# A change to a kernel

A Trainium2 kernel in Tile. Each change is traced through the code before it is run; then its result is given, and at the end why.

## The inputs

From the reference program:

~~~python
kernel_name = 'mk_gnn_resnorm_d4_gnn_r16_a76f2f'
~~~

The reference program's inputs, by name, type and shape:

~~~text
x: float32 [6250, 256]
src: int32 [100000]
dst: int32 [100000]
edge_attr_128: float32 [100000, 128]
edge_weight: float32 [100000]
L0_gnn_W: float32 [256, 256]
L0_gnn_b: float32 [256]
L1_gnn_W1: float32 [256, 256]
L1_gnn_b1: float32 [256]
L1_gnn_W2: float32 [256, 256]
L1_gnn_b2: float32 [256]
L1_gnn_eps: float32 []
L1_gnn_gamma: float32 [256]
L1_gnn_beta: float32 [256]
L2_gnn_eps: float32 [1]
L2_gnn_W1: float32 [256, 256]
L2_gnn_b1: float32 [256]
L2_gnn_g1: float32 [256]
L2_gnn_be1: float32 [256]
L2_gnn_W2: float32 [256, 256]
L2_gnn_b2: float32 [256]
L2_gnn_g2: float32 [256]
L2_gnn_be2: float32 [256]
L3_gnn_w_W: float32 [256, 256]
L3_gnn_w_b: float32 [256]
L3_gnn_ew_W: float32 [128, 256]
L3_gnn_ew_b: float32 [256]
L3_gnn_a_W: float32 [768, 1]
L3_gnn_a_b: float32 [1]
~~~

## The kernel

This version passes the check below. Parts that the changes do not touch are left out, as marked.

~~~python
import math
import concourse.bass as bass
import concourse.tile as tile
from concourse import mybir
from concourse.masks import make_identity
FT = mybir.dt.float32
I32 = mybir.dt.int32
AF = mybir.ActivationFunctionType
OP = mybir.AluOpType
AX = mybir.AxisListType
DVE = mybir.EngineType.DVE
PSUM = bass.MemoryType.PSUM
DRAM = bass.MemoryType.DRAM
P = 128
N = 6250
D = 256
DK = D // P
E = 100000
DE = 128
NB = -(-N // P)
EC = E // P
ET = E - P * EC
NCOL = EC + 1
REG = 16
T = -(-((E + 127 * NB) // P) // REG) * REG
# ... lines 26 to 33 left out
F16 = mybir.dt.float16
I16 = mybir.dt.int16
GT = -(-E // (P * P))
GF = E // (P * P)
STRETCHES = [(0, NCOL, 0, 17)]
S_TILES = sum(n for _, _, _, n in STRETCHES)
TS = NB * S_TILES
S_ROWS = -(-(S_TILES * P * NB + E) // P)
# ... lines 42 to 48 left out
    for c0, c1, t0, n in STRETCHES:
        lo, hi = [], []
# ... lines 51 to 64 left out
WINDOWS = [_windows(min(P, N - b * P)) for b in range(NB)]
W_MAX = max(hi - lo for w in WINDOWS for lo, hi in w)
# ... lines 67 to 69 left out
D_FIRST = [sum(D_TILES[:b]) for b in range(NB)]
D_ROOM = [E] * H1 + [P * t for t in D_TILES[H1:]]
TD = sum(D_TILES)
D_PAD = P * max(D_TILES)
W0 = 2 * D
# ... lines 75 to 80 stand in the diff
    return min(P, N - b * P)
def make_consts(k):
    nc, c = k.nc, k.const
    k.ident = c.tile([P, P], FT, name="ident")
    make_identity(nc, k.ident)
    k.iota_row = c.tile([P, P], FT, name="iota_row")
    nc.gpsimd.iota(k.iota_row, pattern=[[1, P]], base=0, channel_multiplier=0,
                   allow_small_or_imprecise_dtypes=True)
    k.iota_p = c.tile([P, 1], FT, name="iota_p")
    nc.gpsimd.iota(k.iota_p, pattern=[[0, 1]], base=0, channel_multiplier=1,
# ... lines 91 to 112 left out
def place(k, pool, key, addr, bt_row):
# ... lines 114 to 116 left out
    hi = pool.tile([P, NCOL], FT, name="hi")
    nc.vector.tensor_copy(hi, hi_i)
    cnt = pool.tile([P, NB], FT, name="cnt")
    for b in range(NB):
        oh = pool.tile([P, NCOL], FT, name="oh", bufs=2)
        nc.vector.tensor_scalar(oh, hi, float(b), None, op0=OP.is_equal, op1=OP.add,
                                accum_out=cnt[:, b:b + 1])
    before = k.psum.tile([P, NB], FT, name="ps_a")
    nc.tensor.matmul(before, k.upper, cnt, start=True, stop=True)
    total = k.psum.tile([P, NB], FT, name="ps_b")
    nc.tensor.matmul(total, k.ones, cnt, start=True, stop=True)
# ... lines 128 to 134 left out
    first = pool.tile([P, NB], FT, name="first")
# ... lines 136 to 144 left out
    for c0 in range(0, TCH, 4):
        cs = range(c0, min(c0 + 4, TCH))
        pt = k.psum.tile([1, len(cs) * P], FT, name="ps_a")
# ... lines 148 to 150 left out
    pos = pool.tile([P, NCOL], FT, name="pos")
# ... lines 152 to 154 left out
        nc.vector.tensor_scalar(oh, hi, float(b), None, op0=OP.is_equal)
        rank = pool.tile([P, NCOL], FT, name="rank", bufs=2)
# ... lines 157 to 163 left out
    nc.vector.scalar_tensor_tensor(addr, pos_i, float(T), hi_i, op0=OP.mult, op1=OP.add)
# ... lines 165 to 187 left out
        for c0 in range(0, cols, 4):
            n = min(4, cols - c0)
            w_all = (n - 1) * P + n_e
            pa = k.psum.tile([P, 4 * P], FT, name="ps_a")
# ... lines 192 to 198 left out
                pz = k.psum.tile([P, 4 * P], FT, name="ps_b")
# ... lines 200 to 212 left out
    for c0 in range(0, EC, step):
        n = min(step, EC - c0)
        at = pool.tile([P, step, DE], FT, name="at", bufs=3)
        nc.sync.dma_start(at[:, :n, :], full[:, c0:c0 + n, :])
        chunk(at, P, n, out[:, c0:c0 + n])
    at = pool.tile([P, step, DE], FT, name="at", bufs=3)
# ... lines 219 to 221 left out
    _, v = k.nc.values_load_multi_w_load_instructions(
        bt_row[0:1, t0:t0 + REG], engines=[DVE], min_val=0, max_val=NB - 1,
        skip_runtime_bounds_check_because=IN_RANGE)
    return v
def aggregate(k, table, width, idx, loc, scale, bt_row, prepare=None):
    nc = k.nc
    nc.vector.memset(k.acc, 0.0)
    with k.tc.tile_pool(name="gather", bufs=1) as pool:
        for t0 in range(0, T, REG):
# ... lines 231 to 259 left out
    pt = k.psum.tile([P, DK, P], FT, name="ps_a")
# ... lines 261 to 270 left out
def store_block(k, table, b, src, width=D):
# ... lines 272 to 278 left out
    for b0 in range(0, NB, GRP):
# ... lines 280 to 290 left out
        ph = k.psum.tile([P, D], FT, name="ps_b")
# ... lines 292 to 305 left out
    b1 = column(k, pool, a["L1_gnn_b1"], DK, "b1")
# ... lines 307 to 310 left out
    for b0, n in groups():
# ... lines 312 to 319 left out
            py = k.psum.tile([P, GRP * P], FT, name="ps_b")
# ... lines 321 to 324 left out
            pr = k.psum.tile([P, D], FT, name="ps_b")
# ... lines 326 to 352 left out
    b1, g1, be1, b2, g2, be2 = (column(k, pool, a[f"L2_gnn_{n}"], DK, f"c_{n}")
                                for n in ("b1", "g1", "be1", "b2", "g2", "be2"))
# ... lines 355 to 361 left out
            py = k.psum.tile([P, GRP * P], FT, name="ps_b")
# ... lines 363 to 372 left out
    for c, (b0, n) in enumerate(groups()):
# ... lines 374 to 381 left out
    for c, (b0, n) in enumerate(groups()):
        linear(c, b0, n, w2, normed(b0, n, scale, shift), b2, st[1])
    scale, shift = batchnorm(k, pool, st[1], g2, be2, "2")
    for b0, n in groups():
# ... lines 386 to 388 left out
            pt = k.psum.tile([P, DK, P], FT, name="ps_a")
# ... lines 390 to 395 left out
    for b0, n in groups():
        pb = k.psum.tile([P, GRP * P], FT, name="ps_a")
# ... lines 398 to 412 left out
        ph = k.psum.tile([P, D], FT, name="ps_b")
# ... lines 414 to 425 left out
    pt = k.psum.tile([NB, P], FT, name="ps_a")
# ... lines 427 to 439 left out
    for t0 in range(0, T, REG):
# ... lines 441 to 450 left out
            pl = k.psum.tile([P, 4 * P], FT, name="ps_a")
            pe = k.psum.tile([P, 4 * P], FT, name="ps_b")
# ... lines 453 to 479 left out
def load_columns(k, pool, vec, dt, name, pad, shift=0):
# ... lines 481 to 483 left out
    rows = n // P
    nc.vector.memset(t[:, GF, :], pad)
    nc.sync.dma_start(t[:, :GF, :], vec[shift:shift + GF * P * P].rearrange("(g c p) -> c g p", c=P, p=P))
    at = shift + GF * P * P
    nc.sync.dma_start(t[:rows, GF, :], vec[at:at + rows * P].rearrange("(c p) -> c p", p=P))
    nc.sync.dma_start(t[rows:rows + 1, GF, :n - rows * P], vec[at + rows * P:E].rearrange("(o p) -> o p", o=1))
    return t
def to_columns(k, psum, dst, src):
    for g0 in range(0, GT, 4):
        n = min(4, GT - g0)
        pt = psum.tile([P, 4 * P], FT, name="ps_a")
        for i in range(n):
            k.nc.tensor.transpose(pt[:, i * P:(i + 1) * P], src[:, g0 + i, :], k.ident)
        w = min(n * P, NCOL - g0 * P)
        k.nc.scalar.copy(dst[:, g0 * P:g0 * P + w], pt[:, :w])
# ... lines 499 to 505 stand in the diff
        self.pick = pool.tile([P, rows + NB - 1], F16, name="pick")
        nc.gpsimd.memset(self.pick, 0.0)
        nc.gpsimd.memset(self.pick[:, NB - 1:NB], 1.0)
        nc.gpsimd.memset(self.pick[:, NB - 1 + lo0:NB + lo0], 1.0)
        self.before = pool.tile([P, P], F16, name="before")
        nc.vector.tensor_scalar(self.before, k.iota_row, k.iota_p, None, op0=OP.is_gt)
        self.spread = spread = pool.tile([P, NB], F16, name="spread")
        nc.vector.memset(spread, 0.0)
        nc.vector.tensor_scalar(spread[:NB, :], k.iota_row[:NB, :NB], k.iota_p[:NB, :], float(P),
                                op0=OP.is_equal, op1=OP.mult)
        self.first = first = pool.tile([P, 1], FT, name="first")
        nc.vector.tensor_scalar(first, k.iota_p, -float(lo0), None, op0=OP.add)
        nc.vector.tensor_scalar(spread[lo0:rows, :], k.iota_row[lo0:rows, :NB], first[lo0:rows, :],
                                None, op0=OP.is_equal)
        nc.vector.tensor_scalar(first[:lo0, :], k.iota_p[:lo0, :], float(S_TILES * P), None, op0=OP.mult)
        nc.vector.tensor_scalar(first[lo0:, :], first[lo0:, :], float(S_TILES * P), None, op0=OP.mult)
        self.ones = pool.tile([P, 1], FT, name="ones_c")
        nc.gpsimd.memset(self.ones, 1.0)
        self.two = pool.tile([P, NCOL], F16, name="two")
        nc.gpsimd.memset(self.two, 0.0)
        self.pos = pool.tile([P, NCOL], FT, name="pos")
        nc.gpsimd.memset(self.pos, 0.0)
        self.upto = pool.tile([P, NCOL], FT, name="upto")
        self.base = pool.tile([P, NCOL], I32, name="base")
        self.high = pool.tile([P, NCOL], I32, name="high")
    def hot(self, dst, b, lo, hi):
# ... lines 532 to 538 stand in the diff
                nc.tensor.matmul(cnt[:rows, :hi - lo], self.pick[:, NB - 1 - b:NB - 1 - b + rows], oh[:, b, lo:hi],
                                 start=(b == 0), stop=(b == NB - 1))
    def bases(self):
        nc, lo0, rows, upto, base, two = self.k.nc, self.LO, self.ROWS, self.upto, self.base, self.two
        for c0, c1, t0, n in STRETCHES:
            for lo, hi in ((c0, min(c1, 512)), (max(c0, 512), c1)):
                if lo < hi:
                    cnt = self.cnt[lo // 512][:rows, lo % 512:lo % 512 + hi - lo]
                    nc.vector.tensor_tensor_scan(upto[:rows, lo:hi], self.ones[:rows, :].to_broadcast([rows, hi - lo]), cnt,
                                                 0.0 if lo == c0 else upto[:rows, lo - 1:lo],
                                                 op0=OP.mult, op1=OP.add)
                    nc.vector.scalar_tensor_tensor(base[:rows, lo:hi], upto[:rows, lo:hi], self.first[:rows, :], cnt,
                                                   op0=OP.add, op1=OP.subtract)
            if t0:
                nc.vector.tensor_single_scalar(base[:rows, c0:c1], base[:rows, c0:c1], t0 * P, op=OP.add)
        nc.vector.tensor_single_scalar(base[:NB, :], base[:NB, :], 7, op=OP.arith_shift_right)
        nc.vector.tensor_single_scalar(base[lo0:rows, :], base[lo0:rows, :], P - 1, op=OP.bitwise_and)
        nc.vector.tensor_copy(two[:NB, :], base[:NB, :])
        nc.vector.tensor_copy(two[lo0:rows, :], base[lo0:rows, :])
# ... lines 558 to 564 stand in the diff
        nc.vector.copy_predicated(self.pos[:, lo:hi], oh.bitcast(I16), rk)
    def rows(self, part):
        nc = self.k.nc
        lo, hi = self.PARTS[part]
        base, high = self.base[:, lo:hi], self.high[:, lo:hi]
        nc.vector.tensor_copy(base, self.pos[:, lo:hi])
        nc.vector.tensor_single_scalar(high, base, 7, op=OP.arith_shift_right)
        nc.vector.tensor_single_scalar(base, base, P - 1, op=OP.bitwise_and)
        nc.vector.scalar_tensor_tensor(self.addr[:, lo:hi], base, float(S_ROWS), high, op0=OP.mult, op1=OP.add)
    def too_many(self):
        nc, full = self.k.nc, self.pool.tile([NB, len(STRETCHES)], FT, name="full")
        for i, (c0, c1, t0, n) in enumerate(STRETCHES):
            nc.vector.tensor_single_scalar(full[:, i:i + 1], self.upto[:NB, c1 - 1:c1], float(n * P), op=OP.is_gt)
        nc.vector.tensor_reduce(self.over, full, AX.X, OP.add)
class Scores:
    STEP = 12
    def __init__(self, k, pool, psum, attr, ew_w, ew_b, a_w, out, ready):
        self.k, self.pool, self.psum, self.attr, self.out, self.ready = k, pool, psum, attr, out, ready
        nc, v = k.nc, k.nc.vector
        self.w = pool.tile([P, D + 1], FT, name="ew_w")
        nc.sync.dma_start(self.w[:, :D], ew_w)
        self.a = bcast_row(k, pool, a_w[2 * D:3 * D, :], D, "a3")
        self.b = pool.tile([3, D + 1], BF16, name="ew_b8")
        with k.tc.tile_pool(name="score_in", bufs=1) as tmp:
            b = tmp.tile([P, D + 1], FT, name="ew_b")
            nc.sync.dma_start(b[:, :D], bass.AP(tensor=ew_b.tensor, offset=ew_b.offset, ap=[[0, P], [1, D]]))
            for t in (self.w, b):
                scr = tmp.tile([P, D], FT, name="a_scr")
                v.scalar_tensor_tensor(scr, t[:, :D], SLOPE, self.a, op0=OP.mult, op1=OP.mult,
                                       accum_out=t[:, D:D + 1])
            v.tensor_scalar(self.a, self.a, 1.0 - SLOPE, None, op0=OP.mult)
            here = tmp.tile([3, 3], FT, name="ew_here")
            v.tensor_scalar(here, k.iota_row[:3, :3], k.iota_p[:3, :], None, op0=OP.is_equal)
            part = tmp.tile([3, D + 1], BF16, name="ew_part")
            v.memset(self.b, 0.0)
            for i in range(3):
                v.tensor_copy(part, b[:3, :])
                if i < 2:
                    v.tensor_sub(b[:3, :], b[:3, :], part)
# ... lines 604 to 610 stand in the diff
            return
        at = self.at[c] = self.pool.tile([P, self.STEP, DE], FT, name="at", bufs=2)
        if c < EC:
            n = min(self.STEP, EC - c)
            self.k.nc.sync.dma_start(at[:, :n, :],
                                     self.attr[c * P:(c + n) * P, :].rearrange("(c p) d -> p c d", p=P))
        else:
            self.k.nc.sync.dma_start(at[:ET, 0, :], self.attr[P * EC:E, :])
    def turn(self, pool, i):
        c0, n, n_e = self.units[i]
        at, off = (self.at[EC], 0) if c0 == EC else (self.at[c0 // self.STEP * self.STEP], c0 % self.STEP)
        w_all = (n - 1) * P + n_e
        pa = self.psum.tile([P, 4 * P], FT, name="ps_a")
        for j in range(n):
            self.k.nc.tensor.transpose(pa[:, j * P:j * P + n_e], at[:n_e, off + j, :], self.k.ident[:n_e, :n_e])
        a_t = self.a_t[i] = pool.tile([P, 4 * P], FT, name="a_t", bufs=3)
        self.k.nc.scalar.copy(a_t[:, :w_all], pa[:, :w_all])
    def score(self, pool, i):
        nc = self.k.nc
        c0, n, n_e = self.units[i]
# ... lines 631 to 657 stand in the diff
        self.begun = False
    def columns(self, c0, c1):
        nc, tc = self.k.nc, self.k.tc
        for c in range(c0, c1):
            n = P if c < EC else ET
            s = nc.gpsimd.indirect_dma_start(
                out=self.table, out_offset=bass.IndirectOffsetOnAxis(ap=self.addr[:n, c:c + 1], axis=0),
                in_=self.rec[:n, c, :], in_offset=None)
# ... lines 666 to 669 left out
def halves(k, hi, lo, x):
    k.nc.scalar.copy(hi.bitcast(F32R), x)
    k.nc.vector.tensor_sub(lo.bitcast(F32R), x, hi)
def load_block(k, pool, table, b, name="xb", bufs=3):
# ... lines 674 to 691 left out
def one_hots(k, dst, loc, op=OP.is_equal):
# ... lines 693 to 702 left out
    def count(d0):
        d1_ = d0 + d1_n
        spans = [[(max(lo, d0), min(hi, d1_)) for lo, hi in w if lo < d1_ and hi > d0] for w in WINDOWS]
        return max(map(len, spans)), max(sum(hi - lo for lo, hi in s) for s in spans)
# ... lines 707 to 710 left out
    return max(n for n, _ in every), max(n for _, n in every)
class Pairs:
    def __init__(self, k, pool, b, d0, d1, loc, rel):
        self.b, self.d0, self.d1 = b, d0, d1
        self.tiles = [t for t in range(S_TILES) if WINDOWS[b][t][0] < d1 and WINDOWS[b][t][1] > d0]
        self.spans = {t: (max(WINDOWS[b][t][0], d0), min(WINDOWS[b][t][1], d1)) for t in self.tiles}
        t0, n = self.tiles[0], len(self.tiles)
        assert self.tiles == list(range(t0, t0 + n))
        self.t0 = t0
        s = b * S_TILES
        os_max, od_max = most_pairs(d0, d1)
        self.s = pool.tile([P, os_max, P], BF16, name="os", bufs=2)
        one_hots(k, self.s[:, :n, :], loc[:, s + t0:s + t0 + n])
        self.d = pool.tile([P, od_max * P], BF16, name="od", bufs=2)
        self.at, o = {}, 0
        for t, (lo, hi) in self.spans.items():
            w = WINDOWS[b][t][0]
            k.nc.vector.tensor_scalar(self.d[:, o * P:(o + hi - lo) * P], k.iota16[:, (lo - w) * P:(hi - w) * P],
                                      rel[:, s + t:s + t + 1], None, op0=OP.is_equal)
            self.at[t] = o
            o += hi - lo
# ... lines 732 to 748 left out
    def __init__(self, b, h):
        self.n = near_tiles(b, h)
        self.spans = WINDOWS[b][:self.n]
        self.at, o = [], 0
        for lo, hi in self.spans:
            self.at.append(o - lo)
            o += hi - lo
        self.pairs = o
        blocks = range(max(hi for lo, hi in self.spans))
        assert all(self.of(d) for d in blocks)
        self.quads = [blocks[i:i + 4] for i in range(0, len(blocks), 4)]
    def of(self, d):
        return [t for t, (lo, hi) in enumerate(self.spans) if lo <= d < hi]
def by_source(k, pool, psum, hot, h, table, width, idx, loc, rel, load, finish, scale=None):
    nc = k.nc
    near = [Near(b, h) for b in range(NB)]
    units = [(b, q) for b in range(NB) for q in range(len(near[b].quads))]
# ... lines 766 to 772 left out
        for t, (lo, hi) in enumerate(v.spans):
# ... lines 774 to 797 left out
    def build(i):
        b, q = units[i]
        v = near[b]
        if q == 0:
            load(b)
            if b + 1 < NB:
                open_block(b + 1)
        od, by_s = sides[b]
        pa = psum.tile([P, 4 * P], FT, name="ps_q", bufs=2 if exact else 5)
        n = len(v.quads[q])
        for j, d in enumerate(v.quads[q]):
            steps = [(t, x) for t in v.of(d) for x in by_s]
            for m, (t, x) in enumerate(steps):
                o = (v.at[t] + d) * P
                nc.tensor.matmul(pa[:, j * P:(j + 1) * P], od[:, o:o + P], x[:, t, :], start=(m == 0),
                                 stop=(m == len(steps) - 1))
        a = pool.tile([P, 4, P], FT if exact else F32R, name="a_hi", bufs=4)
        nc.scalar.copy(a[:, :n, :].rearrange("p j s -> p (j s)"), pa[:, :n * P])
        return a
# ... lines 817 to 821 left out
    def use(i, a):
        b, q = units[i]
        v = near[b]
        if q == 0:
            sums[b] = psum.tile([P, D], FT, name="ps_g", bufs=2)
        ps, m, n_q = sums[b], S_TILES - v.n, len(v.quads)
        if later:
            later.pop(0)()
        for j in range(q * m // n_q, (q + 1) * m // n_q):
            g = pool.tile([P, width], FT, name="g", bufs=16 if exact else 8)
            col = b * S_TILES + v.n + j
            gather(k, g, table, idx[:, col:col + 1])
            product(ps, far[b][j], g, j == 0, False)
        ds = v.quads[q]
        for j, d in enumerate(ds):
            product(ps, a[:, j, :], hot(d), False, q == n_q - 1 and j == len(ds) - 1)
        if q == n_q - 1:
            later.extend(finish(b, ps))
            del sides[b], far[b], sums[b]
# ... lines 841 to 850 left out
    def load(b):
        made[b, "x"] = load_block(k, pool, a["x"], b)
# ... lines 853 to 869 left out
    b1 = column(k, pool, a["L1_gnn_b1"], DK, "b1")
# ... lines 871 to 875 left out
        def __init__(self, b0, n):
            self.b0, self.n, self.x = b0, n, {}
            self.z_t = pool.tile([P, DK, GRP * P], FT, name="z_t", bufs=2)
# ... lines 879 to 887 left out
                py = k.psum.tile([P, GRP * P], FT, name="ps_b")
# ... lines 889 to 892 left out
                pr = k.psum.tile([P, D], FT, name="ps_b")
# ... lines 894 to 904 left out
        for b0 in range(H1, NB, GRP):
# ... lines 906 to 924 left out
    ones, done, sums = {}, [0], {}
    def open_step(i):
        d0, b = steps[i]
        ones[i] = Pairs(k, pool, b, d0, d0 + 4, loc, rel)
    open_step(0)
    def build(i):
        if i + 1 < len(steps):
            open_step(i + 1)
        d0, b = steps[i]
        p = ones.pop(i)
        pa = psum.tile([P, 4 * P], FT, name="ps_q", bufs=2)
        for m, t in enumerate(p.tiles):
            lo, hi = p.spans[t]
            new = next((d for d in range(lo, hi) if p.of(d)[0] == t), hi)
            for d, e in ((lo, new), (new, hi)):
                if d < e:
                    nc.tensor.matmul(pa[:, (d - d0) * P:(e - d0) * P], p.by_source(t), p.by_target(t, d, e - d),
                                     start=(m == 0), stop=(m == len(p.tiles) - 1 and e == hi))
        at = pool.tile([P, 4, P], F32R, name="a_hi", bufs=3)
        nc.scalar.copy(at.rearrange("p j s -> p (j s)"), pa)
        return at
    def use(i, at):
        d0, b = steps[i]
        if b == 0:
            sums[0] = psum.tile([P, 4, D], FT, name="ps_acc", bufs=1)
        for j in range(4):
            n = rows_of(b)
            sum_halves(k, sums[0][:, j, :], at[:n, j, :], rows_at(b)[:n, :], start=(b == 0 and j % 2 == 0),
                       stop=(b == NB - 1 and j % 2 == 1))
        want = (i + 1) * n_far // len(steps)
        while done[0] < want:
            next(far, None)
            done[0] += 1
        if b == NB - 1:
            g = Group(d0, 4)
            for j in range(4):
                g.add(j, sums[0][:, j, :])
            g.finish()
    stages(len(steps), 1, build, use)
    for _ in far:
        pass
def direct_l2(k, pool, a, hot, idx, loc, rel, scale, x_in, out_rows, out_x, si):
# ... lines 967 to 969 left out
    b1, g1, be1, b2, g2, be2 = (column(k, pool, a[f"L2_gnn_{n}"], DK, f"c_{n}")
                                for n in ("b1", "g1", "be1", "b2", "g2", "be2"))
# ... lines 972 to 978 left out
            py = k.psum.tile([P, GRP * P], FT, name="ps_b")
# ... lines 980 to 989 left out
    with (
        k.tc.tile_pool(name="d2s", bufs=1) as s2,
        k.tc.tile_pool(name="d2s_ps", bufs=2, space=PSUM) as psum,
    ):
        k.psum = psum
        h_t, x_of = {}, {}
        def load(b):
            x_of[b] = load_block(k, s2, x_in, b)
# ... lines 998 to 1011 left out
    with (
        k.tc.tile_pool(name="d2t", bufs=1) as pool2,
        k.tc.tile_pool(name="d2t_ps", bufs=2, space=PSUM) as psum,
    ):
        k.psum = psum
        rows = AttentionRows(k, pool2, psum, a, out_rows, out_x, si)
# ... lines 1018 to 1027 left out
            def load(b):
                made[b, "x"] = load_block(k, pool2, x_in, b, bufs=4)
# ... lines 1030 to 1035 left out
                pt = psum.tile([P, DK, P], FT, name="ps_a", bufs=2)
# ... lines 1037 to 1057 left out
    def __init__(self, k, pool, psum, a, table, out_x, si):
        self.k, self.pool, self.psum, self.table, self.si = k, pool, psum, table, si
        self.w = weight(k, pool, a["L3_gnn_w_W"], D, D, "w3")
        self.bias = pool.tile([1, D], FT, name="b3")
        v = a["L3_gnn_w_b"]
        k.nc.sync.dma_start(self.bias, bass.AP(tensor=v.tensor, offset=v.offset, ap=[[0, 1], [1, D]]))
        self.one = pool.tile([1, P], FT, name="one3")
        k.nc.gpsimd.memset(self.one, 1.0)
        self.a1 = bcast_row(k, pool, a["L3_gnn_a_W"], D, "a1")
        self.a2 = bcast_row(k, pool, a["L3_gnn_a_W"][D:2 * D, :], D, "a2")
        self.ab = bcast_row(k, pool, a["L3_gnn_a_b"], 1, "ab")
        self.x_t = {}
# ... lines 1070 to 1078 left out
        nc.tensor.matmul(z, self.one, self.bias, start=True, stop=False)
# ... lines 1080 to 1095 left out
    for t0 in range(0, TS, P):
# ... lines 1097 to 1102 left out
def direct_l3(k, pool, psum, table, out, idx, loc, te, si, node_row, x_in, also):
# ... lines 1104 to 1120 left out
        own = made[b, "own"] = pool.tile([P, n, P], BF16, name="own", bufs=2)
# ... lines 1122 to 1127 left out
        for t0 in range(0, n, 4):
            w = min(4, n - t0)
            pe = psum.tile([P, 4 * P], FT, name="ps_a", bufs=5)
# ... lines 1131 to 1151 left out
    def weights(b):
# ... lines 1153 to 1157 left out
        own = made.pop((b, "own"))
# ... lines 1159 to 1161 left out
    def sums(b):
        g, s = made.pop((b, "g")), made.pop((b, "s"))
        ps = made[b, "sum"] = psum.tile([P, D + 1], FT, name="ps_g", bufs=2)
# ... lines 1165 to 1168 left out
    def means(b):
        ps = made.pop((b, "sum"))
# ... lines 1171 to 1184 left out
    with k.tc.manual_schedule():
        for i in range(-1, NB + 3):
            for step, lag in steps:
                if 0 <= i - lag < NB:
                    step(i - lag)
            if i == 4:
                also()
def read_records(k, pool, rec):
    r = pool.tile([P, TS, 4], FT, name="rec_in")
# ... lines 1194 to 1199 stand in the diff
    v = lambda x: x.rearrange("p (b t) -> p b t", t=S_TILES)
    for i, (b0, b1) in enumerate(((0, NB - 1), (NB - 1, NB))):
        nc.vector.tensor_tensor(v(wrong)[:, b0:b1, :], v(rel)[:, b0:b1, :],
                                width[:, i, :].unsqueeze(1).to_broadcast([P, b1 - b0, S_TILES]), op=OP.is_ge)
    below = pool.tile([P, TS], FT, name="below")
# ... lines 1205 to 1217 stand in the diff
    rec = dram.tile([P * S_ROWS, 4], FT, name="rec")
    ends = [dram.tile([E + D_PAD], I32, name=f"ends_{s}") for s in "sd"]
    rows1 = dram.tile([N, W0], FT, name="rows1")
    rows3 = dram.tile([N, W3], FT, name="rows3")
    xs = [a["x"]] + [dram.tile([N, D], FT, name=f"x{i}") for i in (1, 2, 3)]
    idx_s = lists.tile([P, TS], I32, name="idx_s")
    loc_s, rel = (lists.tile([P, TS], FT, name=n) for n in ("loc_s", "rel"))
    idx_d = lists.tile([P, TD], I32, name="idx_d")
    loc_d = lists.tile([P, TD], FT, name="loc_d")
    te = lists.tile([P, TS], FT, name="te")
    si = lists.tile([P, NB], FT, name="si")
    node_row = dram.tile([TS, P], F16, name="node_row")
    k.iota16 = lists.tile([P, W_MAX * P], F16, name="iota16")
    nc.gpsimd.iota(k.iota16, pattern=[[1, W_MAX * P]], base=0, channel_multiplier=0,
                   allow_small_or_imprecise_dtypes=True)
    base = [lists.tile([P, 2, S_TILES], FT, name=f"base_w{i}") for i in range(2)]
    for i, b in enumerate((0, NB - 1)):
        for t, (lo, hi) in enumerate(WINDOWS[b]):
            for j, v in enumerate((lo, hi - lo)):
# ... lines 1237 to 1255 stand in the diff
        ):
            node_rows(k, pool, psum, loc_s, node_row)
        with tc.tile_pool(name="kept", bufs=1) as kept:
            keep = kept.tile([P, NA, W0], FT, name="keep")
            with (
                tc.tile_pool(name="d0", bufs=1) as pool,
                tc.tile_pool(name="d0_ps", bufs=2, space=PSUM) as psum,
            ):
                direct_l0(k, pool, psum, a, first, table0, idx_s, loc_s, rel, keep, rows1, xs[1])
# ... lines 1265 to 1267 left out
            with (
                tc.tile_pool(name="d1", bufs=1) as pool,
                tc.tile_pool(name="d1_ps", bufs=1, space=PSUM) as psum,
# ... lines 1271 to 1274 left out
    with tc.tile_pool(name="d2", bufs=1) as pool:
# ... lines 1276 to 1279 left out
        with tc.tile_pool(name="weights_in", bufs=1) as tmp:
# ... lines 1281 to 1289 left out
    with (
        tc.tile_pool(name="d3", bufs=1) as pool,
        tc.tile_pool(name="d3_ps", bufs=2, space=PSUM) as psum,
# ... lines 1293 to 1295 left out
def general(k, a, out, dram):
    nc, tc = k.nc, k.tc
    with tc.tile_pool(name="edges", bufs=1) as edges:
# ... lines 1299 to 1312 left out
        with tc.tile_pool(name="sort", bufs=1) as sort:
# ... lines 1314 to 1336 left out
            with tc.tile_pool(name="lin", bufs=1) as lin:
# ... lines 1338 to 1345 left out
            with tc.tile_pool(name="score", bufs=1) as score:
# ... lines 1347 to 1349 left out
        with tc.tile_pool(name="sorted", bufs=1) as pool:
# ... lines 1351 to 1356 left out
        with tc.tile_pool(name="acc", bufs=1) as acc:
            k.acc = acc.tile([P, NB, D + 1], FT, name="acc")
            aggregate(k, tab[0], D, idx_s, loc_s, None, bt_s)
            with tc.tile_pool(name="l0", bufs=1) as pool:
                finish_l0(k, pool, tab[1])
            aggregate(k, tab[1], D, idx_d, loc_d, None, bt_d)
            with tc.tile_pool(name="l1", bufs=1) as pool:
                finish_l1(k, pool, a, tab[2])
            aggregate(k, tab[2], D, idx_s, loc_s, w_s, bt_s)
            with tc.tile_pool(name="l2", bufs=1) as pool:
                finish_l2(k, pool, a)
            with tc.tile_pool(name="l3", bufs=1) as l3:
# ... lines 1369 to 1372 left out
                with tc.tile_pool(name="l3n", bufs=1) as pool:
                    attention_nodes(k, pool, a, tab[3], sj_table, si)
                rows_everywhere(k, rows, si)
                with tc.tile_pool(name="l3s", bufs=1) as pool:
                    attention_scores(k, pool, sj_table, idx_s, loc_s, t_s, rows, bt_s, e, segmax)
# ... lines 1378 to 1380 left out
                def weights(t0, blk):
                    s = slice(t0, t0 + REG)
                    for t in range(t0, t0 + REG):
                        lookup(k, l3, me, t, loc_s, max_rows, blk[t - t0])
                    nc.vector.tensor_sub(e[:, s], e[:, s], me[:, s])
# ... lines 1386 to 1392 stand in the diff
    with (
        tc.tile_pool(name="prep", bufs=1) as prep,
        tc.tile_pool(name="prep_ps", bufs=2, space=PSUM) as ps,
    ):
        k.psum = ps
        addr = prep.tile([P, NCOL], I32, name="addr")
        r_s = prep.tile([P, NCOL, 4], FT, name="r_s")
        over = prep.tile([NB, 1], FT, name="over")
        sb = prep.tile([P, NCOL], F16, name="sb")
        slots = Slots(k, prep, ps, sb, addr, over)
        src = load_columns(k, prep, a["src"], I32, "src_c", far)
        dst = load_columns(k, prep, a["dst"], I32, "dst_c", far)
        scatter = Scatter(k, r_s, addr, rec, "scatter")
        scores = Scores(k, prep, ps, a["edge_attr_128"], a["L3_gnn_ew_W"], a["L3_gnn_ew_b"], a["L3_gnn_a_W"],
                        r_s[:, :, 3], scatter.columns)
# ... lines 1408 to 1419 stand in the diff
            nc.sync.dma_start(to, none.rearrange("p t f -> p (t f)").unsqueeze(1).to_broadcast([P, 49, TS // 49 * 4]))
            nc.vector.tensor_single_scalar(flat(src), flat(src), P - 1, op=OP.bitwise_and)
            nc.vector.tensor_copy(flat(f2), flat(src))
            nc.vector.tensor_copy(flat(f1), flat(dst))
            scores.load(0)
            scores.load(scores.STEP)
            with tc.tile_pool(name="ranks", bufs=1) as ranks:
                oh = ranks.tile([P, NB, NCOL], F16, name="oh")
                slots.counts(oh)
                to_columns(k, ps, r_s[:, :, 1], f2)
                to_columns(k, ps, r_s[:, :, 0], f1)
                to_columns(k, ps, r_s[:, :, 2], wt)
                slots.bases()
                lo, hi = slots.PARTS[0]
                for b in range(NB):
                    slots.rank(0, b, oh[:, b, lo:hi])
                slots.rows(0)
        with tc.tile_pool(name="score", bufs=1) as pool:
            nxt = load_columns(k, pool, a["dst"], I32, "nxt_c", far, shift=1)
            extra = {}
            def at(i, f, *v):
                extra.setdefault(i, []).append(lambda: f(*v))
            def rank(b):
                lo, hi = slots.PARTS[1]
                t = pool.tile([P, NCOL], F16, name="oh1", bufs=3)[:, :hi - lo]
# ... lines 1445 to 1453 stand in the diff
            def turn_weight(o):
                transposed(k, w_t[:, :, o * P:(o + 1) * P], w_raw[:, o, :])
            def turn(b):
# ... lines 1457 to 1463 stand in the diff
                t = first[:, b, :] if b < FIRST else pool.tile([P, W0], FT, name="hl", bufs=2)
                halves(k, t[:, :D], t[:, D:], h)
                store_block(k, table0, b, t, W0)
            for o in range(DK):
# ... lines 1468 to 1471 left out
            for vec, col, v in ((a["src"], ends[0], 0), (a["dst"], ends[1], 2 * far)):
# ... lines 1473 to 1476 left out
            cnt = pool.tile([P, NB + 1], FT, name="cnt")
            db = pool.tile([P, GT * P], FT, name="db")
            late = pool.tile([P, GT * P], FT, name="late")
            ones = pool.tile([P, P], FT, name="ones_pp")
            def blocks():
                nc.vector.memset(ones, 1.0)
                for i, f in ((dst, db), (nxt, late)):
                    nc.vector.tensor_single_scalar(flat(i), flat(i), 7, op=OP.arith_shift_right)
                    nc.vector.tensor_copy(f, flat(i))
                nc.vector.tensor_tensor(late, late, db, op=OP.is_lt)
                nc.vector.tensor_reduce(cnt[:, NB:], late, AX.X, OP.add)
            def count(b):
                t = pool.tile([P, GT * P], FT, name="oh2", bufs=1)
# ... lines 1490 to 1496 stand in the diff
                end = pool.tile([1, NB], FT, name="end")
                nc.vector.tensor_tensor_scan(end, ones[:1, :NB], n_d[:, :NB], 0.0, op0=OP.mult, op1=OP.add)
                starts = pool.tile([1, NB], I32, name="starts")
                nc.vector.tensor_sub(starts, end, n_d[:, :NB])
                room = pool.tile([1, NB], FT, name="room")
                for b in range(NB):
                    nc.vector.memset(room[:, b:b + 1], float(D_ROOM[b]))
# ... lines 1504 to 1510 stand in the diff
                return starts
            to = pool.tile([P, TD], I32, name="dst_d")
            begin = {}
            def addresses(starts, b0):
                n = min(REG, NB - b0)
                _, v = nc.values_load_multi_w_load_instructions(
                    starts[0:1, b0:b0 + n], engines=[mybir.EngineType.SP], min_val=0, max_val=E,
# ... lines 1518 to 1528 left out
            at(i0, lambda: got.append(limits()))
            for b in range(H1, NB):
                if (b - H1) % REG == 0:
                    at(i0 + 2 + 3 * (b - H1), lambda b=b: addresses(got[0], b))
                at(i0 + 3 + 3 * (b - H1), edges, b, ends[0], idx_d)
                at(i0 + 4 + 3 * (b - H1), edges, b, ends[1], to)
            at(i0 + 6 + 3 * (NB - H1), local)
# ... lines 1536 to 1541 stand in the diff
    k = Ctx()
    k.tc, k.nc = tc, nc
    with (
        tc.tile_pool(name="const", bufs=1) as const,
        tc.tile_pool(name="dram", bufs=1, space=DRAM) as dram,
    ):
        k.const = const
        make_consts(k)
        bad = const.tile([1, 1], FT, name="bad")
        with tc.tile_pool(name="lists", bufs=1) as lists:
# ... lines 1552 to 1556 left out
        with tc.If(v == 1):
            with tc.tile_pool(name="psum_g", bufs=2, space=PSUM) as psum:
# ... lines 1559 to 1583 left out
~~~

## The check

Each version is built for the chip and then run in the instruction-level simulator with its race detector on. The run must end, and the outputs must be finite and agree with the reference within bounds. A version can fail by a data race, a semaphore race, a deadlock, NaN or inf, wrong values, a read of memory that it has not written, or a refusal by the build. The simulator fills memory that was never written with NaN and refuses most reads of bytes that still belong to an earlier tile. Tile gives a tile its slot at its first write; tiles of one tag take their slots in the order in which the code first writes them, while other ready work may be reordered; a deadlock over slots is found when the kernel is built.

## Change 1, to the kernel above

~~~diff
--- before.py
+++ after.py
@@ -75,6 +75,15 @@
 W3 = D + 2
 AWAY = -1e38
 CHUNK = 6
+PLACED = 192
+NONE = N // 2
+def _placed(c):
+    p, q = (N - (NB - 1) * P) / N, P / N
+    lo = p * c * P - 4 * (p * c * P) ** 0.5
+    hi = q * (c + 1) * P + 4 * (q * (c + 1) * P) ** 0.5
+    return max(0, math.floor(lo / P)), math.floor(hi / P) + 1
+IN = [_placed(c) for c in range(PLACED)]
+T_PLACED = max(hi for lo, hi in IN)
 class Ctx:
     pass
 def rows_of(b):
@@ -499,7 +508,7 @@
 class Slots:
     LO = 64
     ROWS = LO + NB
-    PARTS = ((0, 270), (270, NCOL))
+    PARTS = ((0, 288), (288, NCOL))
     def __init__(self, k, pool, psum, sb, addr, over):
         self.k, self.pool, self.psum, self.sb, self.addr, self.over = k, pool, psum, sb, addr, over
         nc, lo0, rows = k.nc, self.LO, self.ROWS
@@ -532,7 +541,7 @@
         self.k.nc.vector.tensor_scalar(dst, self.sb[:, lo:hi], float(b), None, op0=OP.is_equal)
     def counts(self, oh):
         nc, rows = self.k.nc, self.ROWS
-        self.cnt = [self.psum.tile([P, 512], FT, name="ps_rk", bufs=2) for _ in range(2)]
+        self.cnt = [self.psum.tile([P, 512], FT, name="ps_rk", bufs=3) for _ in range(2)]
         for b in range(NB):
             self.hot(oh[:, b, :], b, 0, NCOL)
             for (lo, hi), cnt in zip(((0, 512), (512, NCOL)), self.cnt):
@@ -558,7 +567,7 @@
     def rank(self, part, b, oh):
         nc, rows = self.k.nc, self.ROWS
         lo, hi = self.PARTS[part]
-        rk = self.psum.tile([P, 512], FT, name="ps_rk", bufs=2)[:, :hi - lo]
+        rk = self.psum.tile([P, 512], FT, name="ps_rk", bufs=3)[:, :hi - lo]
         nc.tensor.matmul(rk, self.before, oh, start=True, stop=False)
         nc.tensor.matmul(rk, self.spread[:rows, b:b + 1].to_broadcast([rows, P]), self.two[:rows, lo:hi],
                          start=False, stop=True)
@@ -604,7 +613,15 @@
                 v.scalar_tensor_tensor(self.b, part, here[:, i:i + 1], self.b, op0=OP.mult, op1=OP.add)
         self.ones = pool.tile([3, P], BF16, name="ones3")
         nc.gpsimd.memset(self.ones, 1.0)
-        self.units = [(c, min(4, EC - c), P) for c in range(0, EC, 4)] + [(EC, 1, ET)]
+        own, other = list(range(0, PLACED, self.STEP)), list(range(PLACED, EC, self.STEP)) + [EC]
+        self.order = other[:7]
+        for i, c in enumerate(other[7:]):
+            if i % 2 == 0:
+                self.order += own[i // 2:i // 2 + 1]
+            self.order.append(c)
+        assert len(self.order) == len(own) + len(other)
+        self.units = [(c, min(4, EC - c), P) for c0 in self.order if c0 < EC
+                      for c in range(c0, min(c0 + self.STEP, EC), 4)] + [(EC, 1, ET)]
         self.at, self.a_t = {}, {}
     def load(self, c):
         if c % self.STEP and c != EC or c > EC or c in self.at:
@@ -631,27 +648,86 @@
         a_t = self.a_t.pop(i)
         s = pool.tile([P, 4], FT, name="half", bufs=4)
         for j in range(n):
-            z = self.psum.tile([P, D + 1], FT, name="ps_b", bufs=4)
+            z = self.psum.tile([P, D + 1], FT, name="ps_b", bufs=3)
             nc.tensor.matmul(z[:n_e, :], self.ones[:, :n_e], self.b, start=True, stop=False)
             nc.tensor.matmul(z[:n_e, :], a_t[:, j * P:j * P + n_e], self.w, start=False, stop=True)
             scr = pool.tile([P, D], BF16, name="scr", bufs=2)
             nc.vector.scalar_tensor_tensor(scr[:n_e, :], z[:n_e, :D], 0.0, self.a[:n_e, :], op0=OP.max, op1=OP.mult,
                                            accum_out=s[:n_e, j:j + 1])
             nc.scalar.activation(self.out[:n_e, c0 + j:c0 + j + 1], z[:n_e, D:], AF.Identity, bias=s[:n_e, j:j + 1])
-        self.ready(c0, c0 + n)
+        if c0 >= PLACED:
+            self.ready(c0, c0 + n)
     def run(self, pool, extra):
         n = len(self.units)
         for i in range(n + 3):
             if i < n:
                 c0 = self.units[i][0]
-                self.load(c0)
-                self.load(c0 + self.STEP if c0 + self.STEP < EC else EC)
+                if c0 in self.order:
+                    for c in self.order[self.order.index(c0):][:2]:
+                        self.load(c)
                 self.turn(pool, i)
             if 0 <= i - 1 < n:
                 self.score(pool, i - 1)
+            for lag, f in ((2, "build"), (3, "use")):
+                if 0 <= i - lag < n and self.units[i - lag][0] < PLACED:
+                    getattr(self.placed, f)(self.units[i - lag][0])
             for f in extra.get(i, ()):
                 f()
         assert not any(i > n + 2 for i in extra)
+class Placed:
+    def __init__(self, k, pool, psum, slots, rec, out):
+        self.k, self.pool, self.psum, self.rec, self.out = k, pool, psum, rec, out
+        nc = k.nc
+        self.sb = slots.sb
+        self.at = pool.tile([P, PLACED], FT, name="place")
+        nc.vector.scalar_tensor_tensor(self.at, slots.sb[:, :PLACED], -float(S_TILES * P), slots.pos[:, :PLACED],
+                                       op0=OP.mult, op1=OP.add)
+        firsts = [lo for lo, hi in IN]
+        for lo in sorted(set(firsts) - {0}):
+            c = slice(firsts.index(lo), firsts.index(lo) + firsts.count(lo))
+            nc.vector.tensor_scalar(self.at[:, c], self.at[:, c], -float(lo * P), None, op0=OP.add)
+        self.v = pool.tile([P, PLACED, 6], F32R, name="parts")
+        r = rec[:, :PLACED, :]
+        nc.vector.tensor_scalar(self.v[:, :, 0], r[:, :, 0], -float(NONE), None, op0=OP.add)
+        nc.vector.tensor_scalar(self.v[:, :, 1], r[:, :, 1], 1.0, None, op0=OP.add)
+        self.halves(2, 0, PLACED)
+        self.acc, self.rhs = {}, {}
+    def halves(self, f, c0, c1):
+        x, hi, lo = self.rec[:, c0:c1, f], self.v[:, c0:c1, f], self.v[:, c0:c1, f + 2]
+        self.k.nc.scalar.copy(hi, x)
+        self.k.nc.vector.tensor_sub(lo, x, hi.bitcast(FT))
+    def build(self, c0):
+        nc, k, c = self.k.nc, self.k, slice(c0, c0 + 4)
+        self.halves(3, c0, c0 + 4)
+        one = self.pool.tile([P, 4, NB], F16, name="in_block", bufs=2)
+        nc.vector.tensor_tensor(one, k.iota16[:, :NB].unsqueeze(1).to_broadcast([P, 4, NB]),
+                                self.sb[:, c].unsqueeze(2).to_broadcast([P, 4, NB]), op=OP.is_equal)
+        rhs = self.pool.tile([P, 4, NB, 6], F32R, name="placed_r", bufs=2)
+        nc.vector.tensor_tensor(rhs, one.unsqueeze(3).to_broadcast([P, 4, NB, 6]),
+                                self.v[:, c, :].bitcast(FT).unsqueeze(2).to_broadcast([P, 4, NB, 6]), op=OP.mult)
+        slot = []
+        for j in range(4):
+            lo, hi = IN[c0 + j]
+            slot.append(self.pool.tile([P, max(h - l for l, h in IN) * P], F32R, name="placed_l", bufs=8))
+            nc.vector.tensor_scalar(slot[-1][:, :(hi - lo) * P], k.iota16[:, :(hi - lo) * P],
+                                    self.at[:, c0 + j:c0 + j + 1], None, op0=OP.is_equal)
+        self.rhs[c0] = rhs, slot
+    def use(self, c0):
+        nc = self.k.nc
+        rhs, slot = self.rhs.pop(c0)
+        for j in range(4):
+            lo, hi = IN[c0 + j]
+            for t in range(lo, hi):
+                cols = [c for c, (l, h) in enumerate(IN) if l <= t < h]
+                if c0 + j == cols[0]:
+                    self.acc[t] = self.psum.tile([P, NB, 6], FT, name="ps_rk", bufs=3)
+                nc.tensor.matmul(self.acc[t].rearrange("p b f -> p (b f)"), slot[j][:, (t - lo) * P:(t - lo + 1) * P],
+                                 rhs[:, j, :, :].rearrange("p b f -> p (b f)"), start=(c0 + j == cols[0]),
+                                 stop=(c0 + j == cols[-1]))
+                if c0 + j == cols[-1]:
+                    acc = self.acc.pop(t)
+                    nc.scalar.copy(self.out[:, :, t, :], acc[:, :, 0:4])
+                    nc.vector.tensor_add(self.out[:, :, t, 2:], self.out[:, :, t, 2:], acc[:, :, 4:6])
 class Scatter:
     def __init__(self, k, rec, addr, table, group):
         self.k, self.rec, self.addr, self.table, self.group = k, rec, addr, table, group
@@ -1194,6 +1270,23 @@
     k.nc.sync.dma_start(r.rearrange("p t f -> p (t f)"),
                         rec.rearrange("(p t) f -> p (t f)", p=P)[:, :TS * 4])
     return r
+def read_lists(k, rec, placed, base, idx, loc, rel):
+    nc = k.nc
+    with k.tc.tile_pool(name="lists_in", bufs=1) as pool:
+        for b0, b1 in ((0, 4), (4, NB - 1), (NB - 1, NB)):
+            s = slice(b0 * S_TILES, b1 * S_TILES)
+            table = rec.rearrange("(p t) f -> p t f", p=P)[:, s, :]
+            r = pool.tile([P, (b1 - b0) * S_TILES, 4], FT, name=f"rec_in{b0}")
+            nc.sync.dma_start(r, table)
+            by_block = lambda x: x.rearrange("p (b t) f -> p b t f", t=S_TILES)
+            both = by_block(r)[:, :, :T_PLACED, :]
+            nc.vector.tensor_add(both, both, placed[:, b0:b1, :, :])
+            nc.sync.dma_start(by_block(table)[:, :, :T_PLACED, :], both)
+            nc.vector.tensor_copy(idx[:, s], r[:, :, 0])
+            nc.vector.tensor_copy(loc[:, s], r[:, :, 1])
+            nc.vector.tensor_tensor(rel[:, s].rearrange("p (b t) -> p b t", t=S_TILES), by_block(r)[:, :, :, 0],
+                                    base[:, int(b1 == NB), :].unsqueeze(1).to_broadcast([P, b1 - b0, S_TILES]),
+                                    op=OP.subtract)
 def outside(k, pool, psum, rel, loc, width, bad):
     nc = k.nc
     wrong = pool.tile([P, TS], FT, name="wrong")
@@ -1205,13 +1298,17 @@
     nc.vector.tensor_scalar(below, rel, 0.0, None, op0=OP.is_lt)
     nc.vector.tensor_add(wrong, wrong, below)
     nc.vector.tensor_scalar(below, loc, 0.0, None, op0=OP.is_ge)
-    n = pool.tile([P, 1], FT, name="n_wrong")
-    nc.vector.scalar_tensor_tensor(wrong, wrong, 1.0, below, op0=OP.mult, op1=OP.mult, accum_out=n)
+    n = pool.tile([P, 2], FT, name="n_wrong")
+    nc.vector.scalar_tensor_tensor(wrong, wrong, 1.0, below, op0=OP.mult, op1=OP.mult, accum_out=n[:, 0:1])
+    nc.vector.tensor_reduce(n[:, 1:], below, AX.X, OP.add)
     ones = pool.tile([P, 1], FT, name="ones_w")
     nc.vector.memset(ones, 1.0)
-    total = psum.tile([1, 1], FT, name="ps_c", bufs=1)
-    nc.tensor.matmul(total, n, ones, start=True, stop=True)
-    nc.vector.tensor_tensor(bad, bad, total, op=OP.add)
+    total = psum.tile([1, 2], FT, name="ps_c", bufs=1)
+    nc.tensor.matmul(total, ones, n, start=True, stop=True)
+    nc.vector.tensor_tensor(bad, bad, total[:, 0:1], op=OP.add)
+    lost = pool.tile([1, 1], FT, name="lost")
+    nc.vector.tensor_scalar(lost, total[:, 1:], -1.0, float(E), op0=OP.mult, op1=OP.add)
+    nc.vector.tensor_tensor(bad, bad, lost, op=OP.add)
 def direct(k, a, out, dram, lists, bad):
     nc, tc = k.nc, k.tc
     table0 = dram.tile([N, W0], FT, name="rows0")
@@ -1237,19 +1334,10 @@
                 nc.gpsimd.memset(base[j][:, i, t:t + 1], float(v * P))
     with tc.tile_pool(name="rows", bufs=1) as rows:
         first = rows.tile([P, FIRST, W0], FT, name="first_rows")
-        prepare(k, a, table0, first, rec, ends, idx_d, loc_d, bad)
-        with tc.tile_pool(name="lists_in", bufs=1) as pool:
-            for b0, b1 in ((0, 4), (4, NB - 1), (NB - 1, NB)):
-                t0, t1 = b0 * S_TILES, b1 * S_TILES
-                r = pool.tile([P, t1 - t0, 4], FT, name=f"rec_in{b0}")
-                nc.sync.dma_start(r.rearrange("p t f -> p (t f)"),
-                                  rec.rearrange("(p t) f -> p (t f)", p=P)[:, t0 * 4:t1 * 4])
-                nc.vector.tensor_copy(idx_s[:, t0:t1], r[:, :, 0])
-                nc.vector.tensor_copy(loc_s[:, t0:t1], r[:, :, 1])
-                v = lambda x: x.rearrange("p (b t) -> p b t", t=S_TILES)
-                nc.vector.tensor_tensor(v(rel[:, t0:t1]), r.rearrange("p (b t) f -> p b t f", t=S_TILES)[:, :, :, 0],
-                                        base[0][:, int(b1 == NB), :].unsqueeze(1).to_broadcast([P, b1 - b0, S_TILES]),
-                                        op=OP.subtract)
+        with tc.tile_pool(name="placed", bufs=1) as pool:
+            placed = pool.tile([P, NB, T_PLACED, 4], FT, name="placed")
+            prepare(k, a, table0, first, rec, placed, ends, idx_d, loc_d, bad)
+            read_lists(k, rec, placed, base[0], idx_s, loc_s, rel)
         with (
             tc.tile_pool(name="node_rows", bufs=1) as pool,
             tc.tile_pool(name="node_rows_ps", bufs=2, space=PSUM) as psum,
@@ -1386,7 +1474,7 @@
                     nc.scalar.activation(e[:, s], e[:, s], AF.Exp)
                 aggregate(k, tab[3], D + 1, idx_s, loc_s, e, bt_s, prepare=weights)
                 finish_l3(k, l3, out)
-def prepare(k, a, table0, first, rec, ends, idx_d, loc_d, bad):
+def prepare(k, a, table0, first, rec, placed, ends, idx_d, loc_d, bad):
     nc, tc = k.nc, k.tc
     far = (NB + 1) * P
     flat = lambda t: t.rearrange("p g c -> p (g c)")
@@ -1408,12 +1496,13 @@
         w_raw = weight(k, prep, a["L0_gnn_W"], D, D, "w_raw")
         with tc.tile_pool(name="cols", bufs=1) as cols:
             none = cols.tile([P, TS // 49, 4], FT, name="none")
-            for i, v in enumerate((0.0, -1.0, 0.0, 0.0)):
+            for i, v in enumerate((float(NONE), -1.0, 0.0, 0.0)):
                 nc.gpsimd.memset(none[:, :, i], v)
-            tmp = cols.tile([P, GT, P], I32, name="tmp")
             f1, f2 = (cols.tile([P, GT, P], FT, name=f"f{i}") for i in range(2))
-            nc.vector.tensor_single_scalar(flat(tmp), flat(src), 7, op=OP.arith_shift_right)
-            nc.vector.tensor_copy(flat(f1), flat(tmp))
+            with tc.tile_pool(name="blocks", bufs=1) as blocks:
+                tmp = blocks.tile([P, GT, P], I32, name="tmp")
+                nc.vector.tensor_single_scalar(flat(tmp), flat(src), 7, op=OP.arith_shift_right)
+                nc.vector.tensor_copy(flat(f1), flat(tmp))
             to_columns(k, ps, sb, f1)
             wt = load_columns(k, cols, a["edge_weight"], FT, "wt_c", 0.0)
             to = rec.rearrange("(p t) f -> p (t f)", p=P)[:, :TS * 4].rearrange("p (r f) -> p r f", r=49)
@@ -1445,9 +1534,10 @@
                 slots.hot(t, b, lo, hi)
                 slots.rank(1, b, t)
             for b in range(NB):
-                at(b // 2 + 2, rank, b)
-            at(NB // 2 + 3, slots.rows, 1)
-            at(NB // 2 + 4, slots.too_many)
+                at(b // 3 + 2, rank, b)
+            at(NB // 3 + 3, slots.rows, 1)
+            at(NB // 3 + 4, slots.too_many)
+            at(NB // 3 + 4, lambda: setattr(scores, "placed", Placed(k, pool, ps, slots, r_s, placed)))
             w_t = pool.tile([P, DK, D], FT, name="w_t")
             bias = bcast_row(k, pool, a["L0_gnn_b"], D, "b_row")
             x_ts = {}
@@ -1457,7 +1547,7 @@
                 x_ts[b] = pool.tile([P, DK, P], FT, name="x_t", bufs=2)
                 transposed(k, x_ts[b], load_block(k, pool, a["x"], b))
             def row(b):
-                ph = ps.tile([P, D + 1], FT, name="ps_b", bufs=4)[:, :D]
+                ph = ps.tile([P, D + 1], FT, name="ps_b", bufs=3)[:, :D]
                 times(k, ph, x_ts.pop(b), w_t)
                 h = pool.tile([P, D], FT, name="h", bufs=2)
                 nc.vector.tensor_add(h, bias, ph)
@@ -1490,7 +1580,7 @@
                 nc.vector.tensor_scalar(t, db, float(b), None, op0=OP.is_equal, op1=OP.add,
                                         accum_out=cnt[:, b:b + 1])
             def limits():
-                total = ps.tile([1, NB + 1], FT, name="ps_rk", bufs=2)
+                total = ps.tile([1, NB + 1], FT, name="ps_a")
                 nc.tensor.matmul(total, ones[:, :1], cnt, start=True, stop=True)
                 n_d = pool.tile([1, NB + 1], FT, name="n_d")
                 nc.vector.tensor_copy(n_d, total)
@@ -1504,7 +1594,7 @@
                 wrong = pool.tile([1, NB + 2], FT, name="wrong")
                 nc.vector.tensor_tensor(wrong[:, :NB], n_d[:, :NB], room, op=OP.is_gt)
                 nc.vector.tensor_copy(wrong[:, NB:NB + 1], n_d[:, NB:])
-                n_over = ps.tile([1, 1], FT, name="ps_rk", bufs=2)
+                n_over = ps.tile([1, 1], FT, name="ps_a")
                 nc.tensor.matmul(n_over, ones[:NB, :1], over, start=True, stop=True)
                 nc.vector.tensor_copy(wrong[:, NB + 1:], n_over)
                 nc.vector.tensor_reduce(bad, wrong, AX.X, OP.add)
@@ -1536,6 +1626,7 @@
             at(40, blocks)
             for b in range(NB):
                 at(41 + b // 2, count, b)
+            scores.placed = None
             scores.run(pool, extra)
 def gnn(tc, a, out):
     nc = tc.nc
~~~

### Trace

1. Hunks in order.
 - New constants: `PLACED = 192`, `NONE`, `IN`, `T_PLACED`.
 - `PARTS` splits at 288 instead of 270.
 - PSUM tag `ps_rk` goes from 2 to 3 buffers and `ps_b` from 4 to 3.
 - `Scores.units` follows a new `self.order`: seven chunks from 192 up, then chunks below 192 interleaved with the rest, then `EC`.
 - `score` calls `ready` only for columns from 192 up. `run` loads by `order` and calls `placed.build` and `placed.use`.
 - New class `Placed`: SBUF tags `place`, `parts`, `in_block`, `placed_r`, `placed_l`; PSUM accumulators under `ps_rk`.
 - New `read_lists`: reads `rec`, adds `placed`, writes back, fills idx, loc and rel.
 - `outside` also counts lost edges, in a `[1, 2]` PSUM total.
 - `direct` allocates `placed`; `prepare` takes it. Fill value 0.0 becomes `NONE`; `tmp` moves to an inner pool.
 - `rank`, `rows`, `too_many` move to earlier turns; `limits` uses `ps_a`.

2. Constants. p*P = 106/6250*128 = 2.171 and q*P = 2.621 slots per column.
 - At c = 0: lo is 0 and hi is 2.62+6.48 = 9.1, so (0, 1).
 - At c = 84: lo is 182.4-54.0 = 128.3, so 1; hi is 222.8+59.7 = 282.5, so 3.
 - At c = 191: lo is 414.6-81.4 = 333, so 2; hi is 503.3+89.7 = 593, so 5.
 - `T_PLACED` is 5, under the 17 of `S_TILES`, and the widest window is 3.

3. `PARTS`: 288 and 782-288 = 494 columns, both within the 512 fp32 of a bank. The `oh1` slice `[:, :hi - lo]` follows. Closed.

4. PSUM banks in `prepare`: `ps_a` 2 (pool default), `ps_rk` 3, `ps_b` 3, in total 8, as 2+2+4 was before. One accumulator is 49*6*4 = 1176 bytes, one bank. Are more than three open at once? Tile 0 lives for columns 0..83, tile 1 for 34..151, tile 2 for 76..191, tile 3 for 119..191, tile 4 for 163..191. Columns 76..83 hold tiles 0, 1, 2; columns 163..191 hold 2, 3, 4. Three is the maximum, so the accumulators alone fit. Each has its own bank, so one `start` does not clear another's bits, which the Trainium skill's PSUM page makes a per-bank effect.

5. Order. `own` is 0, 12, ..., 180 (16 chunks); `other` is 192, ..., 780 (50) plus 781, so 51. `order` starts 192, 204, ..., 264; then i = 0 gives 0, 276; i = 1 gives 288; i = 2 gives 12, 300. The 44 remaining entries offer 22 even turns, enough for 16 own chunks; the length is 67 and the assertion holds. Units 0..20 come from columns 192..275; chunk 0 holds units 21..23 and chunk 12 starts at unit 30. The last unit is (781, 1, 32).

6. Does `Placed` exist before its first call? Extra turn 20 builds it (49//3+4), after `rows(1)` on turn 19 and the last `rank` on turn 18. The first `build` comes at i = 23. Column 288 is scored at i = 28 and needs `addr` part 1 from turn 19. Both close.

7. The attribute loads. `load` does `at = self.at[c] = self.pool.tile([P, self.STEP, DE], FT, name="at", bufs=2)`. Who writes this tag first? The context of `prepare` still reads:
 - `scores.load(0)`
 - `scores.load(scores.STEP)`
 These two lines stand after `nc.vector.tensor_copy(flat(f1), flat(dst))`, between the hunk at 1408 and the hunk at 1445. The offsets confirm that nothing in between changes: +88 before the 1408 hunk, one line added in it, +89 at the 1445 hunk. So the first two writes of tag `at` are chunks 0 and 12, and they take both slots.

8. First trip of `run`, i = 0: `c0 = 192`, found in `order`, so `load(192)` and `load(204)`. Neither is in `self.at`, so each makes a new `at` tile. The third tile of the tag needs the slot of chunk 0, freed only after every reader of chunk 0. Those readers are the transposes in `turn` of units 21..23: `at[:n_e, off + j, :]` with `c0 // self.STEP * self.STEP == 0`. The slot of chunk 12 is freed only after units 30..32.

9. Could the scheduler run `turn(21)` early and so free the slot? That turn first writes `pa = self.psum.tile([P, 4 * P], FT, name="ps_a")`. Tiles of one tag are first written in code order, so the `pa` of unit 0 comes first. Unit 0's `pa` is written by transposes of `self.at[192]`, which need the load of 192. The chain is then: load of 192 waits for the release of chunk 0; that release waits for the transposes of unit 21; their `pa` waits behind the `pa` of unit 0; unit 0 waits for the load of 192. `a_t`, also one tag with 3 buffers, repeats the same order. The cycle closes.

10. Does some path drop the early tiles? `load(0)` later returns at `c in self.at`, so the early tile is the one unit 21 reads; nothing replaces it. In the old order units 0..2 read chunk 0, so the two preloads were exactly the first two tiles used. In the new order they are the eighth and tenth chunks. The cycle does not depend on timing.

11. Remaining places.
 - `Placed.build` writes `rhs` over three free dimensions, with the broadcasts as inputs in SBUF; legal on VectorE.
 - The matmul has 294 columns, under 512, and both operands are `F32R` tiles.
 - `use` reads PSUM through ScalarE and VectorE into SBUF, each with one PSUM input.
 - `placed` is read only for tiles below 5, and all five are copied in `use` before `read_lists`.
 - The added score-pool tags are 768 + 4608 + 784 + 9408 + 12288 = 27856 bytes per partition, and `placed` is 3920; the pool total cannot be formed from printed lines.
 - In `outside`, `matmul(total, ones, n)` gives `[1, 2]` from K = 128, which fits its tile.

12. Weighing: steps 7 to 9 give a circular wait over the two `at` slots, certain on every schedule and met while slots are allocated at build time. A refusal for space is only possible, not shown. The forecast is a build that stops on a slot deadlock.

Verdict before the run: it deadlocks (chance of passing: 3 in 100).

### Result

The version deadlocked.

~~~text
DeadlockException: Deadlock detected!
Tile ps_b_745 (needed by I-746, InstMatmult from kernel.py::652) is waiting for a slot of tag 'ps_b' (without tag= or offset=, a tile's tag is its name) of pool 'prep_ps' (bufs=3); all of that tag's slots are held by ps_b_727, ps_b_733, ps_b_739.
Tile at_708 (needed by I-709, InstDMACopy from kernel.py::632) is waiting for a slot of tag 'at' (without tag= or offset=, a tile's tag is its name) of pool 'prep' (bufs=2); all of that tag's slots are held by at_284, at_286.
Tile xb_2999 (needed by I-3000, InstDMACopy from kernel.py::754) is waiting for a slot of tag 'xb' (without tag= or offset=, a tile's tag is its name) of pool 'score' (bufs=3); all of that tag's slots are held by xb_2523, xb_2694, xb_2843.
Tile in_block_2142 (needed by I-2143, InstTensorTensor from kernel.py::703) is waiting for a slot of tag 'in_block' (without tag= or offset=, a tile's tag is its name) of pool 'score' (bufs=2); all of that tag's slots are held by in_block_2031, in_block_2079.
Tile placed_l_2146 (needed by I-2147, InstTensorScalarPtr from kernel.py::712) is waiting for a slot of tag 'placed_l' (without tag= or offset=, a tile's tag is its name) of pool 'score' (bufs=8); all of that tag's slots are held by placed_l_2035, placed_l_2037, placed_l_2039, placed_l_2041, placed_l_2083, placed_l_2085, placed_l_2087, placed_l_2089.
If the tiles on a line above must be live at the same time, raise bufs= for their tag or give some of them another tag.
  line 1671, in kernel: with tile.TileContext(nc) as tc:
~~~

## Trying a fix

Steps 7 to 9 found this: at_284 and at_286 are the two preloads, and at_708 is the load of chunk 192 waiting for their slots. The ps_b, xb, in_block and placed_l lines queue behind it. The preloads must be the first two chunks of `self.order`.

~~~diff
--- before.py
+++ after.py
@@ -1511,6 +1511,6 @@
             nc.vector.tensor_copy(flat(f2), flat(src))
             nc.vector.tensor_copy(flat(f1), flat(dst))
-            scores.load(0)
-            scores.load(scores.STEP)
+            for c in scores.order[:2]:
+                scores.load(c)
             with tc.tile_pool(name="ranks", bufs=1) as ranks:
                 oh = ranks.tile([P, NB, NCOL], F16, name="oh")
~~~

The preloads become chunks 192 and 204, which the first trip finds in `self.at`; each later load reuses the slot of the chunk two earlier in `order`, already transposed by then. No tile or byte is added. At most three accumulators share `ps_rk`, and `in_block` and `placed_l` hold two builds. What the deadlock may have hidden is a wrong value in the placed path, which has never run, so a pass is likely but not sure. Chance of passing: 74 in 100.

The patched version passed the check.

The run confirms the cure: with only the preloads changed, the deadlock is gone and no second fault shows. It does not test the other hunks one by one, and the patched version was not run on a chip. That the `xb` line queues behind the preloads rests partly on the left-out lines of `load_block` and is a guess. The patch gives up no part of the change and keeps two chunks preloaded; no printed line needs the same mend.

## Why change 1 failed

Rule (code and message): preloads may not hold every slot of a rotating tag when their readers all come behind a tile that still needs one of those slots. A slot is freed only when its readers are done, and first writes of one tag keep code order, so here the `pa` of unit 21 stays behind the `pa` of unit 0. The sentence in the section on the fix that the preloads must be the first two chunks is too strict: by the printed code, one slot left for chunk 192 would already break the cycle. In the first kernel units 0 to 2 read chunk 0 and the next units chunk 12, which protected the same lines.

On a chip. The build stops while the instructions are being ordered, so no program exists and nothing reaches a chip.

The trace in hindsight. The forecast was right, and steps 7 to 9 decided it.

Step 10 has a false count, "the eighth and tenth chunks": the order runs 192 to 264 (seven chunks), 0, 276, 288, 12, so chunks 0 and 12 are the eighth and eleventh. This agrees with units 21 and 30 in the trace, and the cycle stands.

Step 12's doubt about space is settled: the patched version changes only the preloads and passes. The trace did not foresee the `ps_b`, `xb`, `in_block` and `placed_l` queues named in the message.

To carry over. When a change reorders the chunks that a loop consumes through a tag of few buffers, check that the preloads written before the loop do not fill the tag with chunks that the new order uses later. Preloading the chunks that it uses first is the plain way to do so. Where the preloads hold every slot of the tag and the readers of all the preloads must come after the readers of the loop's first load, that load waits for ever.
